# A change to a kernel

A Trainium2 kernel in raw Bass. Each change is traced through the code before it is run; then its result is given, and at the end why.

## The inputs

From the reference program:

~~~python
kernel_name = 'mk_adj_resnorm_d4_adj_r2_6f4469'
~~~

The reference program's inputs, by name, type and shape:

~~~text
x: float32 [8, 1024, 128]
adj: int32 [8, 1024, 1024]
L0_gnn_W: float32 [256, 128]
L0_gnn_b: float32 [128]
L1_gnn_W: float32 [128, 128]
L1_gnn_b: float32 [128]
L1_gnn_a: float32 [256]
L2_gnn_W: float32 [128, 128]
L2_gnn_a: float32 [256, 1]
L3_gnn_att_W: float32 [128, 128]
L3_gnn_W0: float32 [128, 128]
L3_gnn_b0: float32 [128]
L3_gnn_W1: float32 [128, 128]
L3_gnn_b1: float32 [128]
~~~

## The kernel

This version passes the check below. Parts that the changes do not touch are left out, as marked.

~~~python
import concourse.bass as bass
from concourse import mybir
from contextlib import ExitStack
F32 = mybir.dt.float32
BF16 = mybir.dt.bfloat16
F32R = mybir.dt.float32r
I32 = mybir.dt.int32
U32 = mybir.dt.uint32
ALU = mybir.AluOpType
ACT = mybir.ActivationFunctionType
AX = mybir.AxisListType
P = 128
SAMPLES = 25
NEG_SLOPE = 0.2
EPS = 1e-5
GROUP = 4
PARTS = 3
HALF = 4
RING = 3
LOWEST = -3.0e38
MASKED = 1000.0
GATHERED = (18, 18)
GATHERED_FIRST = 13
LATE = 6
PAUSE = 256
PAUSED = 1
PICKED = (SAMPLES - GATHERED[0], SAMPLES - GATHERED[1])
PICKS = PICKED[0] + PICKED[1]
MADE_BY = ("AA", "DA", "AA", "AA", "DD", "DA", "AA", "DD", "DA", "DD", "DD", "AA", "AA", "DD")
BESIDE = (1, 5, 6, 8, 13)
PICKED_FIRST = SAMPLES - GATHERED_FIRST
X_PARTS = 2
CHUNKS = 2
RSQRT_GUESS = float(0x5f3759df)
THIRD = 0.375 ** 0.5
class Signal:
    def __init__(self, ctx, nc, name, per, unit=1, ahead=0, first=None):
        self.sem = ctx.enter_context(nc.semaphore(name))
        self.per, self.unit, self.ahead = per, unit, ahead
        self.extra = 0 if first is None else first - per
    def at(self, b, k):
        extra = 0 if isinstance(b, int) and b == 0 else self.extra
        return b * (self.per * self.unit) + (k + self.ahead + extra) * self.unit
    def raised_by(self, instruction):
        return instruction.then_inc(self.sem, self.unit)
class Steps:
    def __init__(self, eng):
        self.settle = eng.drain
    def done(self, instruction):
        pass
    def link(self, instruction):
        self.settle()
FIRST_TILES = 12
FIRST_POOL = {3: 0, 7: 1, 10: 2, 12: 3, 14: 4, 17: 5, 20: 6, 23: 7}
FIRST_LISTS = 11
FIRST_FEEDS = {7: 0, 13: 1}
FEED_PLACE = {0: 0, 1: 1, 2: 2, 3: 7}
FEED = {0: (1, 2), 1: (1, 3), 2: (2, 0), 3: (2, 1)}
SIDE = {"layer 0": [("keys", 1, 1)],
        "gat 1": [("members", 1, 1)],
        "gat 1 heads": [("keys", 1, 2), ("pool", 1, 0)],
        "gat 2": [("members", 1, 2)],
        "gat 2 heads": [("keys", 1, 3), ("pool", 1, 1)],
        "attention": [("pool", 1, 2)],
        "tile 2": [("pool a", 1, 3)],
        "tile 3": [("pool b", 1, 3)],
        "tile 4": [("members a", 1, 3)],
        "tile 5": [("members b", 1, 3)],
        "tile 6": [("members c", 1, 3)],
        "steps": [("pool", 1, 4), ("keys", 2, 0), ("members", 2, 0)],
        "last step": [("pool", 1, 5)],
        "half": [("pool", 1, 6)],
        "end": [("pool", 1, 7)]}
def gathered_slots(b, t):
    return GATHERED_FIRST if isinstance(b, int) and b == 0 else GATHERED[t // HALF]
def gathered_up_to(b, t):
    return sum(gathered_slots(b, i) for i in range(t % RING, t + 1, RING))
def chunks_made(engine, q, c=0):
    return sum(by.count(engine) for by in MADE_BY[:q]) + (MADE_BY[q][:c].count(engine) if c else 0)
def half_and_slot(b, q):
    if isinstance(b, int) and b == 0:
        return divmod(q, PICKED_FIRST)
    return (0, q) if q < PICKED[0] else (1, q - PICKED[0])
def wanted(b, q):
    h, slot = half_and_slot(b, q)
    return 2 * (gathered_slots(b, h * HALF) + slot) + 1
def late_rows(t):
    return LATE if t == 7 else 0
def tops(b):
    return -(-gathered_slots(b, 0) // 8) * 8
def ring_tiles(i, tiles):
    return len(range(i, tiles, RING))
def exists(b, ahead, graphs, in_loop):
    return in_loop or b + ahead < graphs
def build_graph_layers(nc, x, adj, w0, b0, w1, b1, a1, w2, a2, watt, w3a, b3a, w3b, b3b, out):
    B, N, C = x.shape
    T = N // P
    PAIRS = T // 2
    G = N // GROUP
    GP = P // GROUP
    LOOPED = B - 2
    TOP = tops(1)
    assert C == P and T == 2 * HALF and LOOPED % 2 == 0
    x_rows = x.rearrange("b n c -> (b n) c")
    x_tiles = x.rearrange("b (t p) c -> b p t c", p=P)
    out_tiles = out.rearrange("b (t p) c -> b p t c", p=P)
    adj_tiles = adj.rearrange("b (t p) m -> b t p m", p=P)
    with ExitStack() as ctx:
        def sb(name, shape, dt=F32):
            return ctx.enter_context(nc.sbuf_tensor(name, shape, dt))
        def ps(name, shape, dt=F32):
            return ctx.enter_context(nc.psum_tensor(name, shape, dt))
        def signal(name, per, unit=1, ahead=0, first=None):
            return Signal(ctx, nc, name, per, unit, ahead, first)
        ident = sb("ident", [P, P])
        ident_masked = sb("ident_masked", [P, P], BF16)
        minus_one = sb("minus_one", [P, 1])
        plus_one = sb("plus_one", [P, 1])
        minus_count = sb("minus_count", [P, PICKED[0]])
        pack_w = sb("pack_w", [P, HALF, P], BF16)
        group_bits = sb("group_bits", [P, 2, 2 * P], BF16)
        packed_t = sb("packed_t", [P, 2, 2, P], BF16)
        group_key = sb("group_key", [P, G])
        w0_sb = sb("w0_sb", [P, 2, P])
        bias_parts = sb("bias_parts", [PARTS, 4, 1, P], BF16)
        ones_bf = sb("ones_bf", [PARTS, P], BF16)
        gat_w1 = sb("gat_w1", [P, P])
        gat_wt0 = sb("gat_wt0", [P, P])
        gat_a = [sb(f"gat_a{l}", [P, 2]) for l in range(2)]
        gat_srow = [sb(f"gat_srow{l}", [P, 2, P]) for l in range(2)]
        b1_row = sb("b1_row", [1, P])
        b1_col = sb("b1_col", [P, 1])
        score_bias = sb("score_bias", [P, 2])
        neg_score_bias = sb("neg_score_bias", [P, 2])
        watt_sb = sb("watt_sb", [P, P])
        w3_sb = [sb(f"w3_sb{l}", [P, P]) for l in range(2)]
        count_through = sb("count_through", [P, P], BF16)
        count_rest = sb("count_rest", [P, P], BF16)
        count_all = sb("count_all", [P, P], BF16)
        adj_in = sb("adj_in", [P, 2, N], I32)
        adj_bf = sb("adj_bf", [P, 2, N], BF16)
        adj_less_1 = sb("adj_less_1", [P, 2, N], BF16)
        adj_t = [sb(f"adj_t{i}", [P, T, N], BF16) for i in range(2)]
        degree = [sb(f"degree{i}", [P, T]) for i in range(2)]
        isolated = [sb(f"isolated{i}", [P, T]) for i in range(2)]
        connected = [sb(f"connected{i}", [P, T]) for i in range(2)]
        pool_floor = [sb(f"pool_floor{i}", [P, T]) for i in range(2)]
        keys = sb("keys", [P, 2, G])
        top_keys = sb("top_keys", [P, 2, TOP])
        top_int = sb("top_int", [P, 2, TOP], I32)
        top_base = sb("top_base", [P, 2, TOP], I32)
        top_bit = sb("top_bit", [P, GROUP, 2, TOP], I32)
        members = keys[:, :, 0:GROUP * TOP].rearrange("p i (g k) -> p i g k", g=GROUP)
        top_members = sb("top_members", [P, 2, TOP])
        missing = sb("missing", [P, 2, max(GATHERED)])
        row_base = sb("row_base", [P, 1])
        row_f = sb("row_f", [P, 2, max(GATHERED)])
        rows = sb("rows", [P, T, max(GATHERED)], U32)
        gathered = sb("gathered", [P, RING, max(GATHERED) * C])
        pause = sb("pause", [P, -(-max(GATHERED) // (4 * PAUSED)), PAUSE], BF16)
        running = sb("running", [P, T, N // 2], BF16)
        hot = [sb(f"hot{c}", [P, T // CHUNKS, N // 2], F32R) for c in range(CHUNKS)]
        x_parts = [sb(f"x_part{i}", [P, T, C], F32R) for i in range(X_PARTS)]
        best_t = sb("best_t", [P, N])
        pooled = sb("pooled", [P, T, C])
        xs = [sb(f"xs{i}", [P, T, C]) for i in range(2)]
        xt = sb("xt", [P, N])
        row_gain = sb("row_gain", [P, N])
        queries = row_gain
        work = sb("work", [P, 3, N])
        relu_part = work[:, 0, :].rearrange("p (t c) -> p t c", t=T)
        exp_part = work[:, 1, :].rearrange("p (t c) -> p t c", t=T)
        probs_t = sb("probs_t", [P, T, N])
        pooled_t = probs_t[:, 0, :]
        bias_in = work[0:PARTS, 1, P:P + 4 * P].rearrange("p (b a c) -> p b a c", b=4, a=1)
        gat_w = [probs_t[:, 0, 0:P], gat_w1[:, :]]
        gat_wt = [gat_wt0[:, :], probs_t[:, 0, P:2 * P]]
        bias_rest = work[0:PARTS, 2, 0:4 * P].rearrange("p (b a c) -> p b a c", b=4, a=1)
        bias_part = work[0:PARTS, 2, 4 * P:6 * P].bitcast(BF16).rearrange("p (b a c) -> p b a c", b=4, a=1)
        gat_arep = [work[:, 0, l * 2 * P:(l + 1) * 2 * P].rearrange("p (h c) -> p h c", h=2) for l in range(2)]
        b1_rep = work[:, 1, 0:P]
        group_key_i = row_gain[:, 0:G].bitcast(I32)
        values = sb("values", [P, T, C + 1])
        head = xt[:, :].rearrange("p (t c) -> p t c", t=T)
        iso_row = work[0:1, 2, :]
        x_sum = sb("x_sum", [P, 2])
        value_sum = sb("value_sum", [1, C + 1])
        n_nodes = sb("n_nodes", [1, 1])
        top_score = sb("top_score", [P, 2])
        recip_diag = sb("recip_diag", [P, 2, P])
        neg_top = sb("neg_top", [P, 1])
        crest = sb("crest", [P, 1])
        row_shift = sb("row_shift", [P, 1])
        col_shift = sb("col_shift", [P, 1])
        col_gap = sb("col_gap", [P, T])
        col_gain = sb("col_gain", [P, T])
        recip = sb("recip", [P, T])
        neg_max = sb("neg_max", [P, T])
        row_sum = sb("row_sum", [P, T])
        stats = sb("stats", [P, T, 6])
        moments = sb("moments", [P, T, 2])
        rstd = sb("rstd", [P, T])
        spread = sb("spread", [P, T])
        error = sb("error", [P, T])
        offset = sb("offset", [P, T])
        spare = ps("spare", [P, 512])
        packed = ps("packed", [P, 2, G])
        big = ps("big", [P, 4 * 512])
        side = ps("side", [P, N])
        low, high = big[:, 0:N], big[:, N:2 * N]
        low_t = low.rearrange("p (t c) -> p t c", t=T)
        high_t = high.rearrange("p (t c) -> p t c", t=T)
        heads = big[:, :].rearrange("p (t c) -> p t c", t=T)
        side_t = side[:, :].rearrange("p (t c) -> p t c", t=T)
        halves = [slice(0, 512), slice(512, 1024)]
        def pick_bank(b, q):
            if isinstance(b, int) and b == 0:
                return big[:, 0:512] if q % 2 == 1 else spare[:, :]
            return side[:, 512:1024] if q in BESIDE else spare[:, :]
        x_split = signal("x_split", 1)
        count_psum = signal("count_psum", 2 * T)
        count_taken = signal("count_taken", 2 * T)
        hot_made = signal("hot_made", chunks_made("A", PICKS), first=0)
        hot_apart = signal("hot_apart", chunks_made("A", PICKS), first=0)
        hot_ready = signal("hot_ready", chunks_made("D", PICKS), first=2 * PICKED_FIRST * CHUNKS)
        hot_used = signal("hot_used", PICKS * CHUNKS, first=2 * PICKED_FIRST * CHUNKS)
        pick_maxed = signal("pick_maxed", PICKS, first=2 * PICKED_FIRST)
        weights = ctx.enter_context(nc.semaphore("weights"))
        consts = ctx.enter_context(nc.semaphore("consts"))
        counting = ctx.enter_context(nc.semaphore("counting"))
        reps_ready = ctx.enter_context(nc.semaphore("reps_ready"))
        setup_psum = ctx.enter_context(nc.semaphore("setup_psum"))
        setup_done = ctx.enter_context(nc.semaphore("setup_done"))
        adj_loaded = [signal(f"adj_loaded{i}", T, 16, ahead=FIRST_TILES // 2) for i in range(2)]
        x_loaded = [signal(f"x_loaded{i}", 1, 8) for i in range(2)]
        out_stored = signal("out_stored", 1, 16, ahead=1)
        adj_converted = signal("adj_converted", T)
        adj_narrowed = signal("adj_narrowed", T)
        adj_t_ready = [signal(f"adj_t_ready{i}", T // 2, 16) for i in range(2)]
        packed_ready = signal("packed_ready", PAIRS)
        packed_read = signal("packed_read", PAIRS)
        packed_taken = signal("packed_taken", PAIRS, first=0)
        packed_turned = signal("packed_turned", PAIRS, 16, first=0)
        rows_ready = signal("rows_ready", PAIRS)
        late_ring = (T - 1) % RING
        rows_gathered = [signal(f"rows_gathered{i}", gathered_up_to(1, max(range(i, T, RING))) - (i == late_ring) * LATE, 16,
                                first=ring_tiles(i, T) * GATHERED_FIRST - (i == late_ring) * LATE)
                         for i in range(RING)]
        late_gathered = signal("late_gathered", LATE, 16)
        paused = signal("paused", T)
        gathers_begun = ctx.enter_context(nc.semaphore("gathers_begun"))
        loads_begun = ctx.enter_context(nc.semaphore("loads_begun"))
        rows_pooled = signal("rows_pooled", T)
        pooled_turned = signal("pooled_turned", 2)
        pooled_t_ready = signal("pooled_t_ready", 2)
        x_turned = signal("x_turned", 8)
        xt_ready = signal("xt_ready", 8)
        sage_psum = signal("sage_psum", 2)
        iso_turned = signal("iso_turned", 1)
        iso_ready = signal("iso_ready", 1)
        norm_scale = signal("norm_scale", 4)
        x_normed = signal("x_normed", 4, ahead=1)
        x_normed2 = signal("x_normed2", 4)
        cols_psum = signal("cols_psum", 2)
        col_row_psum = signal("col_row_psum", 2)
        col_row_read = signal("col_row_read", 2)
        row_psum = signal("row_psum", 2)
        shifts_ready = signal("shifts_ready", 2)
        row_gain_ready = signal("row_gain_ready", 2)
        value_gain_ready = signal("value_gain_ready", 2)
        z_psum = signal("z_psum", 4)
        z_ready = signal("z_ready", 2)
        sum_psum = signal("sum_psum", 2)
        sum_ready = signal("sum_ready", 2)
        gat_probs = signal("gat_probs", 2 * T)
        gat_heads = signal("gat_heads", 2 * T // 2)
        head_scaled = signal("head_scaled", 4)
        exp_made = signal("exp_made", 4)
        elu_ready = signal("elu_ready", 4)
        q_psum = signal("q_psum", 1)
        q_ready = signal("q_ready", 1)
        xw_psum = signal("xw_psum", 4)
        xw_ready = signal("xw_ready", 4)
# ... lines 284 to 292 left out
        N_CONST = 11 + PICKED[0] + GROUP + HALF - 1
# ... lines 294 to 302 left out
        WEIGHTS_IN = 16 * len(loads)
        @block.sync
        def _(sp):
            def load_adj(b, t, freed=None, count=None):
                source = adj_tiles[b, t]
                if freed is not None:
                    sp.wait_ge(freed.sem, count)
                    sp.sem_inc(loads_begun, 1)
                adj_loaded[t % 2].raised_by(sp.dma_start(adj_in[:, t % 2, :], source))
            def turn(b, slot, t):
                sp.wait_ge(adj_converted.sem, adj_converted.at(b, t + 1))
                sp.sem_inc(loads_begun, 1)
                adj_t_ready[t % 2].raised_by(sp.dma_start_transpose(adj_t[slot][:, :, t * P:(t + 1) * P],
                                                                    adj_bf[:, t % 2, :]))
            def turn_packed(b, pair):
                sp.wait_ge(packed_taken.sem, packed_taken.at(b, pair + 1))
                if not (isinstance(b, int) and b == 1 and pair == 0):
                    sp.sem_inc(loads_begun, 1)
                    sp.wait_ge(packed_read.sem, packed_read.at(b, pair))
                sp.sem_inc(loads_begun, 1)
                packed_turned.raised_by(sp.dma_start_transpose(
                    packed_t[:, :, :, :].rearrange("p h i g -> p (h i) g"),
                    group_bits[:, :, :].rearrange("p h n -> p (h n)")))
            def load_next(b, t):
                load_adj(b, t, adj_converted, adj_converted.at(b, t - 1))
            def load_x(b, slot):
                if not (isinstance(b, int) and b < 2):
                    sp.wait_ge(out_stored.sem, out_stored.at(b - 1, 0))
                sp.dma_start(xs[slot][:, :, :], x_tiles[b]).then_inc(x_loaded[slot].sem, 16)
# ... lines 332 to 389 left out
        def _(pool):
# ... lines 391 to 398 left out
            for bit in range(GROUP):
                nc.gpsimd.affine_select(out=pack_w[:, 0, 0:GP], in_=pack_w[:, 0, 0:GP], compare_op=ALU.not_equal,
                                        fill=float(1 << bit), base=bit, pattern=[[GROUP, GP]],
                                        channel_multiplier=-1).then_inc(consts, 1)
                pool.wait_ge(consts, 6 + bit)
            for j in range(1, HALF):
                nc.gpsimd.tensor_copy(pack_w[:, j, j * GP:(j + 1) * GP], pack_w[:, 0, 0:GP]).then_inc(consts, 1)
            nc.gpsimd.memset(value_sum[:, C:C + 1], float(N)).then_inc(consts, 1)
            nc.gpsimd.memset(n_nodes[:, :], float(N)).then_inc(consts, 1)
            nc.gpsimd.memset(count_all[:, :], 2.0).then_inc(consts, 1)
            nc.gpsimd.memset(plus_one[:, :], 1.0).then_inc(consts, 1)
            for s in range(PICKED[0]):
                nc.gpsimd.memset(minus_count[:, s:s + 1], -float(wanted(1, s))).then_inc(consts, 1)
            steps = (count_through, 1), (count_rest, -1)
            for k, (table, step) in enumerate(steps):
# ... lines 414 to 422 left out
            def gather(b, t):
# ... lines 424 to 433 left out
                for k in range(gathered_slots(b, t)):
                    late = k >= gathered_slots(b, t) - late_rows(t)
                    (late_gathered if late else rows_gathered[t % RING]).raised_by(pool.indirect_dma_start(
                        out=gathered[:, t % RING, k * C:(k + 1) * C], out_offset=None, in_=x_rows,
                        in_offset=bass.IndirectOffsetOnAxis(ap=rows[:, t, k:k + 1], axis=0)))
                    if k % PAUSED == PAUSED - 1:
# ... lines 440 to 448 left out
        def _(act):
            def convert(b, slot, pair, graph, place):
                for t in (2 * pair, 2 * pair + 1):
                    act.wait_ge(adj_loaded[t % 2].sem, adj_loaded[t % 2].at(graph, place + 1))
                    if not (isinstance(b, int) and b == 0 and t < 2):
                        act.wait_ge(adj_t_ready[t % 2].sem, adj_t_ready[t % 2].at(b, t // 2))
                    adj_converted.raised_by(nc.scalar.activation(
                        adj_bf[:, t % 2, :], adj_in[:, t % 2, :], ACT.Copy,
                        accum_out=degree[slot][:, t:t + 1]))
            def narrow(b, t, place):
                act.wait_ge(adj_loaded[t % 2].sem, adj_loaded[t % 2].at(b, place + t // 2 + 1))
                if t >= 2:
                    act.wait_ge(logits_psum.sem, logits_psum.at(b, t - 1))
                adj_narrowed.raised_by(nc.scalar.activation(
                    adj_less_1[:, t % 2, :], adj_in[:, t % 2, :], ACT.Identity, bias=minus_one[:, 0:1]))
            def take_count(b, h, j):
                act.wait_ge(count_psum.sem, count_psum.at(b, T * h + j + 1))
                if j == 0 and not (isinstance(b, int) and b == 0 and h == 0):
                    if h == 0 or isinstance(b, int) and b == 0:
                        act.wait_ge(hot_ready.sem, hot_ready.at(b, h * PICKED_FIRST * CHUNKS))
                        if not (isinstance(b, int) and b < 2):
                            act.wait_ge(hot_made.sem, hot_made.at(b, 0))
# ... lines 471 to 476 left out
            def make_hot(b, q):
                h, s = half_and_slot(b, q)
                s += GATHERED[h] - GATHERED[0]
                per = T // CHUNKS
                for c in range(CHUNKS):
                    if MADE_BY[q][c] != "A":
                        continue
                    act.wait_ge(count_taken.sem, count_taken.at(b, T * h + per * (c + 1)))
                    act.wait_ge(hot_used.sem, hot_used.at(b, CHUNKS * (q - 1) + c + 1))
                    hot_apart.raised_by(nc.scalar.activation(
                        hot[c][:, :, :], running[:, per * c:per * (c + 1), :], ACT.Abs, bias=minus_count[:, s:s + 1]))
# ... lines 488 to 490 left out
            def take_packed(b, pair):
                act.wait_ge(packed_ready.sem, packed_ready.at(b, pair + 1))
                if not (isinstance(b, int) and b == 1 and pair == 0):
                    act.wait_ge(packed_turned.sem, packed_turned.at(b, pair))
                packed_taken.raised_by(nc.scalar.copy(group_bits[:, :, :], packed[:, :, :]))
            def take_fed(b, layer, in_loop):
                ahead, pair = FEED[layer]
                if exists(b, ahead, B, in_loop):
                    take_packed(b + ahead, pair)
            def feed(b, slot, layer, in_loop):
                ahead, pair = FEED[layer]
                if exists(b, ahead, B, in_loop):
                    convert(b + ahead, (slot + ahead) % 2, pair, b, FEED_PLACE[layer])
            def take_xt(b, layer):
                if layer == 0 and not (isinstance(b, int) and b == 0):
                    act.wait_ge(x_normed.sem, x_normed.at(b, 0))
                for h in range(2):
                    act.wait_ge(x_turned.sem, x_turned.at(b, 2 * layer + h + 1))
                    xt_ready.raised_by(nc.scalar.activation(xt[:, halves[h]], low[:, halves[h]], ACT.Copy,
                                                            accum_out=x_sum[:, h:h + 1]))
            def norm_half(b, slot, layer):
                act.wait_ge(norm_scale.sem, norm_scale.at(b, layer + 1))
                for t in range(T // 2, T):
                    if layer == 3 and t == T - 1:
                        act.wait_ge(x_normed.sem, x_normed.at(b, 4))
                    last = nc.scalar.activation(xs[slot][:, t, :], xs[slot][:, t, :], ACT.Identity,
                                                scale=rstd[:, t:t + 1], bias=offset[:, t:t + 1])
                x_normed2.raised_by(last)
            def take_xw(b, step, src):
                for h in range(2):
                    tiles = slice(HALF * h, HALF * h + HALF)
                    act.wait_ge(xw_psum.sem, xw_psum.at(b, 2 * step + h + 1))
                    xw_ready.raised_by(nc.scalar.copy(values[:, tiles, 0:C], src[:, tiles, :]))
# ... lines 524 to 562 left out
            def graph(b, slot, in_loop):
# ... lines 564 to 576 left out
                act.wait_ge(q_psum.sem, q_psum.at(b, 1))
                q_ready.raised_by(nc.scalar.mul(queries[:, :], high, float(C) ** -0.5))
                place = 3 if exists(b, 2, B, in_loop) else 2 if exists(b, 1, B, in_loop) else -2
                for t in range(2):
                    narrow(b, t, place)
                take_xw(b, 0, low_t)
                for t in range(T + 2):
                    if t < T:
# ... lines 585 to 587 left out
                        att_exp.raised_by(nc.scalar.activation(work[:, t % 3, :], (low, high)[t % 2], ACT.Exp,
                                                               bias=neg_max[:, t:t + 1],
                                                               accum_out=row_sum[:, t:t + 1]))
                        if t + 2 < T:
                            narrow(b, t + 2, place)
# ... lines 593 to 615 left out
            def first_feed(b, pair):
                convert(b, b, pair, 0, b * T // 2 + pair - FIRST_TILES // 2)
# ... lines 618 to 651 left out
        def _(pe):
# ... lines 653 to 675 left out
            def spare_counted(b, h):
                pe.wait_ge(count_taken.sem, count_taken.at(b, T * h + T))
            def spare_maxed(b, q):
                pe.wait_ge(pick_maxed.sem, pick_maxed.at(b, q + 1))
            def count(b, slot, h, j):
                if j:
                    pe.wait_ge(count_taken.sem, count_taken.at(b, T * h + j))
                    nc.tensor.matmul(spare[:, :], count_rest[:, :], adj_t[slot][:, j - 1, halves[h]], start=False,
                                     stop=False, skip_group_check=True)
                count_psum.raised_by(nc.tensor.matmul(spare[:, :], count_through[:, :], adj_t[slot][:, j, halves[h]],
                                                      start=(j == 0), stop=(j == T - 1), skip_group_check=True))
            def count_in_two(b, slot, h, j):
                bank = side[:, 0:512] if j % 2 else spare[:, :]
                if j >= 2:
                    pe.wait_ge(count_taken.sem, count_taken.at(b, T * h + j - 1))
                    nc.tensor.matmul(bank, count_rest[:, :], adj_t[slot][:, j - 2, halves[h]], start=False,
                                     stop=False, skip_group_check=True)
                if j >= 1:
                    nc.tensor.matmul(bank, count_all[:, :], adj_t[slot][:, j - 1, halves[h]], start=(j == 1),
                                     stop=False, skip_group_check=True)
                count_psum.raised_by(nc.tensor.matmul(bank, count_through[:, :], adj_t[slot][:, j, halves[h]],
                                                      start=(j == 0), stop=(j >= T - 2), skip_group_check=True))
            def count_first(b, slot):
                for j in range(T):
                    count_in_two(b, slot, 0, j)
            def pick_tiles(b, q, tiles):
                per = T // CHUNKS
                for m in tiles:
                    c = m // per
                    if m % per == 0:
                        if isinstance(b, int) and b == 0:
                            pe.wait_ge(hot_ready.sem, hot_ready.at(b, CHUNKS * q + c + 1))
                        elif MADE_BY[q][c] == "D":
                            pe.wait_ge(hot_ready.sem, hot_ready.at(b, chunks_made("D", q, c) + 1))
# ... lines 710 to 717 left out
            def pick(b, q):
                if q == 0:
                    pe.wait_ge(x_split.sem, x_split.at(b, 1))
                pick_tiles(b, q, range(T))
            def feed(b, slot, layer, in_loop):
                ahead, pair = FEED[layer]
                if exists(b, ahead, B, in_loop):
                    pack(b + ahead, (slot + ahead) % 2, pair)
            def add_bias(dst, i):
                for h in range(2):
                    nc.tensor.matmul(dst[:, HALF * h:HALF * h + HALF, :], ones_bf[:, :],
                                     bias_parts[:, i, :, :].to_broadcast([PARTS, HALF, P]),
                                     start=True, stop=False, skip_group_check=True)
            def project(dst, w, tiles, biased):
                for t in tiles:
                    last = nc.tensor.matmul(dst[:, t, :], xt[:, t * P:(t + 1) * P], w, start=not biased,
                                            stop=True, skip_group_check=True)
                return last
            def turn_x(b, slot, layer):
                for h in range(2):
                    if layer:
                        half_normed = (x_normed, x_normed2)[h]
                        pe.wait_ge(half_normed.sem, half_normed.at(b, layer))
                    for t in range(HALF * h, HALF * h + HALF):
                        last = nc.tensor.transpose(low[:, t * P:(t + 1) * P], xs[slot][:, t, :], ident[:, :])
                    x_turned.raised_by(last)
# ... lines 744 to 873 left out
                def first_step(h, tiles):
                    for m in tiles:
                        last = nc.tensor.matmul(low[:, halves[h]], values[:, m, 0:C], probs_t[:, m, halves[h]],
                                                start=(m == 0), stop=(m == T - 1))
                    return last
# ... lines 879 to 980 left out
        def _(dve):
            steps = Steps(dve)
            done, settle, link = steps.done, steps.settle, steps.link
            def bc(ap, shape):
                return ap.to_broadcast(shape)
            def top_lists(dst, src, count):
                for k in range(0, count, 8):
                    if k:
                        for i in range(2):
                            done(nc.vector.match_replace(out=src[i], in_to_replace=dst[:, i, k - 8:k],
                                                         in_values=src[i], imm_value=0.0))
                        settle()
                    for i in range(2):
                        done(nc.vector.max(dst[:, i, k:k + 8], src[i]))
                    settle()
            def find_keys(b, slot, pair):
# ... lines 997 to 999 left out
                else:
                    dve.wait_ge(packed_turned.sem, packed_turned.at(b, pair + 1))
                nc.vector.tensor_scalar(isolated[slot][:, two], degree[slot][:, two], 0.0, None, ALU.is_equal)
                nc.vector.tensor_scalar(connected[slot][:, two], degree[slot][:, two], 0.0, None, ALU.is_gt)
                nc.vector.tensor_scalar(pool_floor[slot][:, two], degree[slot][:, two], float(SAMPLES), LOWEST,
                                        ALU.is_gt, ALU.mult)
                for i in range(2):
                    if isinstance(b, int) and b == 0:
                        done(nc.vector.scalar_tensor_tensor(out=keys[:, i, :], in0=packed[:, i, :], scalar=0.0,
                                                            in1=group_key[:, :], op0=ALU.is_gt, op1=ALU.mult))
                    else:
                        done(nc.vector.scalar_tensor_tensor(
                            out=keys[:, i, :].rearrange("p (h g) -> p h g", h=2), in0=packed_t[:, :, i, :], scalar=0.0,
                            in1=group_key[:, :].rearrange("p (h g) -> p h g", h=2), op0=ALU.is_gt, op1=ALU.mult))
                settle()
                if isinstance(b, int) and b == 0:
                    packed_read.raised_by(nc.vector.tensor_tensor(keys[:, :, :], keys[:, :, :], packed[:, :, :],
                                                                  ALU.add))
                else:
                    for i in range(2):
                        half_keys = keys[:, i, :].rearrange("p (h g) -> p h g", h=2)
                        last = nc.vector.tensor_tensor(half_keys, half_keys, packed_t[:, :, i, :], ALU.add)
                    packed_read.raised_by(last)
                settle()
                top_lists(top_keys, [keys[:, i, :] for i in range(2)], tops(b))
            def split_keys(b, slot, pair):
                k = tops(b)
                link(nc.vector.tensor_copy(top_int[:, :, 0:k], top_keys[:, :, 0:k]))
                done(nc.vector.tensor_scalar(top_base[:, :, 0:k], top_int[:, :, 0:k], GROUP, 2,
                                             ALU.logical_shift_right, ALU.logical_shift_left))
                for bit in range(GROUP):
                    done(nc.vector.tensor_scalar(top_bit[:, bit, :, 0:k], top_int[:, :, 0:k], bit, 1,
                                                 ALU.logical_shift_right, ALU.bitwise_and))
                settle()
                for bit in range(GROUP):
                    done(nc.vector.scalar_tensor_tensor(out=members[:, :, bit, 0:k], in0=top_base[:, :, 0:k],
                                                        scalar=float(bit), in1=top_bit[:, bit, :, 0:k],
                                                        op0=ALU.subtract, op1=ALU.mult))
                settle()
            def sort_members(b, slot, pair):
                k = tops(b)
                top_lists(top_members, [members[:, i, :, 0:k] for i in range(2)], k)
            def list_rows(b, slot, pair):
                two = slice(2 * pair, 2 * pair + 2)
                n = gathered_slots(b, 2 * pair)
                first = top_members[:, :, 0:n]
                link(nc.vector.scalar_tensor_tensor(out=missing[:, :, 0:n], in0=first, scalar=0.0,
                                                    in1=bc(top_members[:, :, 0:1], [P, 2, n]),
                                                    op0=ALU.is_equal, op1=ALU.mult))
                link(nc.vector.tensor_tensor(row_f[:, :, 0:n], missing[:, :, 0:n], first, ALU.add))
                link(nc.vector.tensor_scalar(row_f[:, :, 0:n], row_f[:, :, 0:n], -1.0, float(N), ALU.mult, ALU.add))
                rows_ready.raised_by(nc.vector.tensor_scalar(rows[:, two, 0:n], row_f[:, :, 0:n], float(N - 1),
                                                             row_base[:, 0:1], ALU.min, ALU.add))
                if pair == PAIRS - 1:
                    dve.wait_ge(rows_ready.sem, rows_ready.at(b, PAIRS))
                    link(nc.vector.tensor_scalar(row_base[:, :], row_base[:, :], float(N), None, ALU.add))
            def find_members(b, slot, pair):
                for stage in (split_keys, sort_members, list_rows):
                    stage(b, slot, pair)
            def pool_tile(b, slot, t):
                ring = rows_gathered[t % RING]
                n = gathered_slots(b, t)
                late = late_rows(t)
                dve.wait_ge(ring.sem, ring.at(b, gathered_up_to(b, t) - late))
                if t == 0 and not (isinstance(b, int) and b == 0):
                    dve.wait_ge(pooled_turned.sem, pooled_turned.at(b, 0))
                rows_of = gathered[:, t % RING, :].rearrange("p (k c) -> p c k", c=C)
                if late and isinstance(b, int) and b == B - 1:
                    early = gathered[:, (t + 1) % RING, 0:C]
                    link(nc.vector.tensor_reduce(early, rows_of[:, :, 0:n - late], AX.X, ALU.max))
                    link(nc.vector.tensor_scalar(early, early, connected[slot][:, t:t + 1],
                                                 pool_floor[slot][:, t:t + 1], ALU.mult, ALU.max))
                    dve.wait_ge(late_gathered.sem, late_gathered.at(b, LATE))
                    link(nc.vector.tensor_reduce(pooled[:, t, :], rows_of[:, :, n - late:n], AX.X, ALU.max))
                    rows_pooled.raised_by(nc.vector.scalar_tensor_tensor(
                        out=pooled[:, t, :], in0=pooled[:, t, :], scalar=connected[slot][:, t:t + 1], in1=early,
                        op0=ALU.mult, op1=ALU.max))
                    return
                if late:
                    dve.wait_ge(late_gathered.sem, late_gathered.at(b, LATE))
                link(nc.vector.tensor_reduce(pooled[:, t, :], rows_of[:, :, 0:n], AX.X, ALU.max))
                rows_pooled.raised_by(nc.vector.tensor_scalar(
                    pooled[:, t, :], pooled[:, t, :], connected[slot][:, t:t + 1], pool_floor[slot][:, t:t + 1],
                    ALU.mult, ALU.max))
            def pool_first_half(b, slot, t):
                ring = rows_gathered[t % RING]
                dve.wait_ge(ring.sem, ring.at(b, gathered_up_to(b, t)))
                done(nc.vector.tensor_reduce(
                    pooled[:, t, 0:C // 2], gathered[:, t % RING, :].rearrange("p (k c) -> p c k", c=C)[
                        :, 0:C // 2, 0:gathered_slots(b, t)], AX.X, ALU.max))
            def pool_second_half(b, slot, t):
                link(nc.vector.tensor_reduce(
                    pooled[:, t, C // 2:C], gathered[:, t % RING, :].rearrange("p (k c) -> p c k", c=C)[
                        :, C // 2:C, 0:gathered_slots(b, t)], AX.X, ALU.max))
                rows_pooled.raised_by(nc.vector.tensor_scalar(
                    pooled[:, t, :], pooled[:, t, :], connected[slot][:, t:t + 1], pool_floor[slot][:, t:t + 1],
                    ALU.mult, ALU.max))
            def side_work(b, slot, place, in_loop):
                stages = {"keys": find_keys, "members": find_members, "pool": pool_tile,
                          "pool a": pool_first_half, "pool b": pool_second_half,
                          "members a": split_keys, "members b": sort_members, "members c": list_rows}
                for stage, ahead, i in SIDE[place]:
                    if exists(b, ahead, B, in_loop):
                        stages[stage](b + ahead, (slot + ahead) % 2, i)
            def split_x(b, slot):
                dve.wait_ge(x_loaded[slot].sem, x_loaded[slot].at(b, 2 - slot))
                if not (isinstance(b, int) and b == 0):
                    dve.wait_ge(hot_used.sem, hot_used.at(b, 0))
                link(nc.vector.tensor_copy(x_parts[0][:, :, :], xs[slot][:, :, :]))
                x_split.raised_by(nc.vector.tensor_tensor(x_parts[1][:, :, :], xs[slot][:, :, :],
                                                          x_parts[0][:, :, :].bitcast(F32), ALU.subtract))
            def make_hot(b, q, chunks=range(CHUNKS)):
                h, s = half_and_slot(b, q)
                per = T // CHUNKS
                for c in chunks:
                    if not (isinstance(b, int) and b == 0) and MADE_BY[q][c] != "D":
                        continue
                    dve.wait_ge(count_taken.sem, count_taken.at(b, T * h + per * (c + 1)))
                    if q or not (isinstance(b, int) and b == 0):
                        dve.wait_ge(hot_used.sem, hot_used.at(b, CHUNKS * (q - 1) + c + 1))
                    hot_ready.raised_by(nc.vector.tensor_scalar(
                        hot[c][:, :, :], running[:, per * c:per * (c + 1), :],
                        float(wanted(b, q)), None, ALU.is_equal))
            def max_pick(b, q):
                h, s = half_and_slot(b, q)
                settle()
                dve.wait_ge(hot_used.sem, hot_used.at(b, CHUNKS * (q + 1)))
                picked = pick_bank(b, q)
                if s == 0:
                    pick_maxed.raised_by(nc.vector.tensor_copy(best_t[:, halves[h]], picked))
                else:
                    pick_maxed.raised_by(nc.vector.tensor_tensor(best_t[:, halves[h]], best_t[:, halves[h]],
                                                                 picked, ALU.max))
            def half_stats(slot, h):
                for t in range(HALF * h, HALF * h + HALF):
                    done(nc.vector.bn_stats(stats[:, t, :], xs[slot][:, t, :]))
            def layer_norm(slot):
                settle()
                for t in range(T):
                    done(nc.vector.bn_aggr(moments[:, t, :], stats[:, t, :]))
                settle()
                link(nc.vector.tensor_scalar(spread[:, :], moments[:, :, 1], EPS, None, ALU.add))
                link(nc.vector.tensor_scalar(rstd[:, :].bitcast(I32), spread[:, :].bitcast(I32), -0.5, RSQRT_GUESS,
                                             ALU.mult, ALU.add))
                link(nc.vector.tensor_tensor(error[:, :], rstd[:, :], rstd[:, :], ALU.mult))
                link(nc.vector.scalar_tensor_tensor(out=error[:, :], in0=error[:, :], scalar=-0.5,
                                                    in1=spread[:, :], op0=ALU.mult, op1=ALU.mult))
                link(nc.vector.scalar_tensor_tensor(out=rstd[:, :], in0=error[:, :], scalar=1.5,
                                                    in1=rstd[:, :], op0=ALU.add, op1=ALU.mult))
                link(nc.vector.tensor_tensor(error[:, :], rstd[:, :], rstd[:, :], ALU.mult))
                link(nc.vector.scalar_tensor_tensor(out=error[:, :], in0=error[:, :], scalar=-THIRD,
                                                    in1=spread[:, :], op0=ALU.mult, op1=ALU.mult))
                link(nc.vector.scalar_tensor_tensor(out=error[:, :], in0=error[:, :], scalar=THIRD * 10 / 3,
                                                    in1=error[:, :], op0=ALU.add, op1=ALU.mult))
                link(nc.vector.scalar_tensor_tensor(out=rstd[:, :], in0=error[:, :], scalar=1.875,
                                                    in1=rstd[:, :], op0=ALU.add, op1=ALU.mult))
                norm_scale.raised_by(nc.vector.scalar_tensor_tensor(
                    out=offset[:, :], in0=moments[:, :, 0], scalar=-1.0, in1=rstd[:, :],
                    op0=ALU.mult, op1=ALU.mult))
                for t in range(T // 2):
                    last = nc.vector.tensor_scalar(xs[slot][:, t, :], xs[slot][:, t, :], moments[:, t, 0:1],
                                                   rstd[:, t:t + 1], ALU.subtract, ALU.mult)
                x_normed.raised_by(last)
            def gat(b, slot, layer, in_loop):
                picks = exists(b, 1, B, in_loop)
                if picks:
                    for q in (0, 1) if layer == 1 else (4, 5):
                        max_pick(b + 1, q)
                side_work(b, slot, f"gat {layer}", in_loop)
                l = layer - 1
                dve.wait_ge(col_row_psum.sem, col_row_psum.at(b, layer))
                col_row_read.raised_by(nc.vector.tensor_reduce(top_score[:, 1:2], high, AX.X, ALU.max))
                dve.wait_ge(row_psum.sem, row_psum.at(b, layer))
                link(nc.vector.tensor_reduce(top_score[:, 0:1], low, AX.X, ALU.max))
                link(nc.vector.tensor_scalar(neg_top[:, :], top_score[:, 1:2], -1.0, neg_score_bias[:, l:l + 1],
                                             ALU.mult, ALU.add))
                dve.wait_ge(cols_psum.sem, cols_psum.at(b, layer))
                cols = side[:, 0:2 * T].rearrange("p (t h) -> p h t", h=2)
                done(nc.vector.tensor_scalar(col_gap[:, :], cols[:, 1, :], score_bias[:, l:l + 1], neg_top[:, 0:1],
                                             ALU.add, ALU.add))
                link(nc.vector.tensor_scalar(crest[:, :], top_score[:, 0:1], neg_top[:, 0:1], 0.0,
                                             ALU.subtract, ALU.max))
                nc.vector.tensor_scalar(row_shift[:, :], crest[:, :], neg_top[:, 0:1], NEG_SLOPE - 1.0,
                                        ALU.add, ALU.mult)
                shifts_ready.raised_by(nc.vector.tensor_scalar(col_shift[:, :], crest[:, :], NEG_SLOPE - 1.0, None,
                                                               ALU.mult))
                dve.wait_ge(row_gain_ready.sem, row_gain_ready.at(b, layer))
                for j in range(T):
                    gat_probs.raised_by(nc.vector.scalar_tensor_tensor(
                        out=probs_t[:, j, :], in0=row_gain[:, :], scalar=col_gain[:, j:j + 1],
                        in1=adj_t[slot][:, j, :], op0=ALU.max, op1=ALU.mult))
                if picks:
                    max_pick(b + 1, 2 if layer == 1 else 6)
                side_work(b, slot, f"gat {layer} heads", in_loop)
                if picks and layer == 1:
                    make_hot(b + 1, 4)
                    max_pick(b + 1, 3)
                if picks and layer == 2:
                    make_hot(b + 1, 7, [0])
                def take_heads(h):
                    tiles = slice(HALF * h, HALF * h + HALF)
                    dve.wait_ge(gat_heads.sem, gat_heads.at(b, (l * T + HALF * h + HALF) // 2))
                    link(nc.vector.reciprocal(recip[:, tiles], heads[:, tiles, C]))
                    head_scaled.raised_by(nc.vector.tensor_tensor(
                        relu_part[:, tiles, :], heads[:, tiles, 0:C],
                        recip[:, tiles].rearrange("p (t a) -> p t a", a=1).to_broadcast([P, HALF, C]), ALU.mult))
                def add_heads(h):
                    tiles = slice(4 * h, 4 * h + 4)
                    dve.wait_ge(head_scaled.sem, head_scaled.at(b, 2 * l + h + 1))
                    link(nc.vector.scalar_tensor_tensor(out=xs[slot][:, tiles, :], in0=relu_part[:, tiles, :],
                                                        scalar=0.0, in1=xs[slot][:, tiles, :],
                                                        op0=ALU.max, op1=ALU.add))
                    dve.wait_ge(elu_ready.sem, elu_ready.at(b, 2 * l + h + 1))
                    link(nc.vector.scalar_tensor_tensor(out=xs[slot][:, tiles, :], in0=exp_part[:, tiles, :],
                                                        scalar=-1.0, in1=xs[slot][:, tiles, :],
                                                        op0=ALU.mult, op1=ALU.add))
                    half_stats(slot, h)
                if picks:
                    for h in range(2):
                        take_heads(h)
                    if layer == 2:
                        make_hot(b + 1, 7, [1])
                    add_heads(0)
                    make_hot(b + 1, 5 if layer == 1 else 8)
                    add_heads(1)
                else:
                    for h in range(2):
                        take_heads(h)
                        add_heads(h)
                layer_norm(slot)
            def graph(b, slot, in_loop):
                flat = xs[slot][:, :, :].rearrange("p t c -> p (t c)")
                side_work(b, slot, "layer 0", in_loop)
                for h in range(2):
                    dve.wait_ge(pooled_turned.sem, pooled_turned.at(b, h + 1))
                    pooled_t_ready.raised_by(nc.vector.tensor_tensor(pooled_t[:, halves[h]], high[:, halves[h]],
                                                                     best_t[:, halves[h]], ALU.max))
                if exists(b, 1, B, in_loop):
                    split_x(b + 1, 1 - slot)
                for h in range(2):
                    dve.wait_ge(sage_psum.sem, sage_psum.at(b, h + 1))
                    link(nc.vector.scalar_tensor_tensor(out=flat[:, halves[h]], in0=low[:, halves[h]], scalar=0.0,
                                                        in1=flat[:, halves[h]], op0=ALU.max, op1=ALU.add))
                    half_stats(slot, h)
                if exists(b, 1, B, in_loop):
# ... lines 1245 to 1254 left out
                for t in range(T + 1):
# ... lines 1256 to 1259 left out
                    if t >= 1:
# ... lines 1261 to 1264 left out
                        diag_ready.raised_by(nc.vector.tensor_scalar(
                            recip_diag[:, (t + 1) % 2, :], ident[:, :], recip[:, t - 1:t], None, ALU.mult))
                    if t == 4 and picks:
                        max_pick(b + 1, 9)
# ... lines 1269 to 1277 left out
                for h in range(2):
                    dve.wait_ge(att_tanh.sem, att_tanh.at(b, 2 + h + 1))
                    link(nc.vector.tensor_tensor(
                        flat[:, halves[h]], flat[:, halves[h]],
                        head[:, HALF * h:HALF * h + HALF, :].rearrange("p t c -> p (t c)"), ALU.add))
                    half_stats(slot, h)
                    if h == 0:
# ... lines 1285 to 1305 left out
            for k in range(PARTS):
# ... lines 1307 to 1309 left out
                if k == 0:
                    last = nc.vector.tensor_scalar(bias_parts[:, :, :, :], bias_part, ident[0:PARTS, 0:1], None,
                                                   ALU.mult)
                else:
                    last = nc.vector.scalar_tensor_tensor(
                        out=bias_parts[:, :, :, :], in0=bias_part, scalar=ident[0:PARTS, k:k + 1],
                        in1=bias_parts[:, :, :, :], op0=ALU.mult, op1=ALU.add)
                settle()
            for stage in (find_keys, find_members):
# ... lines 1319 to 1341 left out
_INS = ['x', 'adj', 'L0_gnn_W', 'L0_gnn_b', 'L1_gnn_W', 'L1_gnn_b', 'L1_gnn_a', 'L2_gnn_W', 'L2_gnn_a',
        'L3_gnn_att_W', 'L3_gnn_W0', 'L3_gnn_b0', 'L3_gnn_W1', 'L3_gnn_b1']
def kernel(**inputs):
# ... lines 1345 to 1350 left out
    for name in _INS:
        a = _np.ascontiguousarray(inputs[name])
        arrays[f"in_{name}_dram"] = a
        args.append(nc.dram_tensor(f"in_{name}_dram", a.shape, _mybir.dt.from_np(a.dtype), kind="ExternalInput").ap())
    out = nc.dram_tensor("out_0_dram", inputs["x"].shape, _mybir.dt.float32, kind="ExternalOutput").ap()
# ... lines 1356 to 1359 left out
~~~

## The check

Each version is built for the chip and then run in the instruction-level simulator with its race detector on. The run must end, and the outputs must be finite and agree with the reference within bounds. A version can fail by a data race, a semaphore race, a deadlock, NaN or inf, wrong values, a read of memory that it has not written, or a refusal by the build. The simulator fills memory that was never written with NaN and refuses most reads of bytes that still belong to an earlier tile.

## Change 1, to the kernel above

~~~diff
--- before.py
+++ after.py
@@ -160,6 +160,7 @@
         pause = sb("pause", [P, -(-max(GATHERED) // (4 * PAUSED)), PAUSE], BF16)
         running = sb("running", [P, T, N // 2], BF16)
         hot = [sb(f"hot{c}", [P, T // CHUNKS, N // 2], F32R) for c in range(CHUNKS)]
+        hot_sum = sb("hot_sum", [P, CHUNKS])
         x_parts = [sb(f"x_part{i}", [P, T, C], F32R) for i in range(X_PARTS)]
         best_t = sb("best_t", [P, N])
         pooled = sb("pooled", [P, T, C])
@@ -1119,7 +1120,7 @@
                         dve.wait_ge(hot_used.sem, hot_used.at(b, CHUNKS * (q - 1) + c + 1))
                     hot_ready.raised_by(nc.vector.tensor_scalar(
                         hot[c][:, :, :], running[:, per * c:per * (c + 1), :],
-                        float(wanted(b, q)), None, ALU.is_equal))
+                        float(wanted(b, q)), None, ALU.is_equal, ALU.add, accum_out=hot_sum[:, c:c + 1]))
             def max_pick(b, q):
                 h, s = half_and_slot(b, q)
                 settle()
~~~

### Trace

1. Hunk 1 adds `hot_sum = sb("hot_sum", [P, CHUNKS])`: F32, 128 partitions, 2 columns, 8 bytes per partition. Hunk 2 alters the Vector engine's `make_hot`. The `tensor_scalar` that writes `hot[c]` from `running` gains `ALU.add` as second op and `accum_out=hot_sum[:, c:c + 1]`. Semaphores, waits and loop bounds keep their form.

2. Space. N=1024, C=128, G=256, TOP=24. Large SBUF items in bytes: `adj_t` 32768, `probs_t` 32768, `gathered` 3·18·128·4 = 27648, `hot` 16384, `work` 12288, `adj_in`, `running`, `x_parts` and `xs` 8192 each, `adj_bf`, `adj_less_1`, `best_t`, `pooled`, `xt` and `row_gain` 4096 each, `values` 4128, `pause` 2560, `keys` 2048, `gat_srow` 2048. With the smaller constants and statistics the printed allocations come to about 205,840. The Trainium skill's SBUF page gives about 208 KiB usable, 212,992 bytes. More than 6,000 bytes remain, so 8 bytes, even rounded up, fit.

3. Operands. The input is `running[:, per * c:per * (c + 1), :]`, BF16 [128, 4, 512]; the output is F32R of the same shape; the accumulator output is F32 [128, 1], all in SBUF. No PSUM is touched. The Trainium skill's VectorE page describes an op that also writes out its accumulator, and its PSUM page names `tensor_scalar` with such an output, so the form exists. The sum is at most 4·512 ones in fp32, which is exact, and the destination is not a narrow dtype.

4. Does the second `ALU.add` with scalar `None` change `hot[c]`? There is no second scalar to add. With an accumulator output, the second op reads as the reduction that folds the 2048 results. The elementwise value stays the 0/1 result of `is_equal`. The Trainium skill does not say how this builder spells the reduction, so a small risk of refusal remains here.

5. Write after write on `hot_sum[:, c]`. On b=0, q=0, c=0 writes column 0 and c=1 writes column 1: different bytes. For q=1, c=0 the wait is `hot_used.at(0, CHUNKS * (q - 1) + c + 1)` = 1. PE reads chunk 0 of pick 0 only after `hot_ready.at(b, CHUNKS * q + c + 1)` = 1, which the first writer raises on completion. The chain writer, `hot_ready`, PE, `hot_used`, Vector orders the second write after the first. The PE line that raises `hot_used` is left out of `pick_tiles`; the wait's count shows its use.

6. Last trip of b=0: q=23, c=1 waits for 2·22+2 = 46, chunk 1 of pick 22. Entering b=1, q=1 has `MADE_BY` "DA", so c=0 is a Vector chunk. It waits for `hot_used` at 48 + 2·0 + 1 = 49, past all 48 uses of b=0, so both old columns are complete.

7. Middle trip on b=1: q=4 is "DD". Chunk 0 was last a Vector chunk at q=1, with q=2 and q=3 made by the other engine. The wait is 48+2·3+1 = 55, which includes PE's use of q=1's chunk. PE waits there on `hot_ready.at(b, chunks_made("D", q, c) + 1)`. Chunk 1 of q=4 waits for 56, which covers every earlier chunk 1. `make_hot(b + 1, 7, [0])` and `[1]` use columns 0 and 1 separately.

8. Does anyone read `hot_sum`? No printed line does, and the omitted lines cannot know the new name, since the diff adds no use there. So neither a stale read nor a read of unwritten bytes arises. The other engine's `make_hot` writes `hot[c]` through `ACT.Abs` and never writes this buffer.

9. Does the accumulator disturb neighbours? The next Vector accumulation users are `tensor_reduce` and `bn_stats`, self-contained instructions with their own outputs. The uOp flop warnings concern sequences that carry state between instructions, and no printed sequence does. `hot_ready` is still raised once per chunk, so its `per` and `first` counts hold. A slower op moves timing only; PE still waits on completion.

10. Forecast: no fault is found. The riskiest new access is the repeated write of `hot_sum[:, c:c + 1]`, closed by `dve.wait_ge(hot_used.sem, hot_used.at(b, CHUNKS * (q - 1) + c + 1))`. The residual doubt is the builder's acceptance of the accumulate form. A pass is expected.

Verdict before the run: it passes the check (chance of passing: 84 in 100).

### Result

The version passed the check. It also gave the right result on a Trainium2 chip.

## Why change 1 passed

A near version failed with a data race:

~~~text
RaceCondition: Single-core race (core 0)
WRITE(hot_sum) without proper synchronization with prior op WRITE(hot_sum) which is DVE instruction #115, but this WRITE is only synchronized with DVE instructions through #113.
Prior Instruction I-7829 : DVE TensorScalarPtr wait:S[count_taken]>=4 out=[dt.float32r@hot0_set:[[2048, 128], [1, 2048]], dt.float32@hot_sum_set:[[1, 128], [1, 1]]] in=[dt.bfloat16@running_set:[[4096, 128], [1, 2048]], 27] op0=AluOpType.is_equal reverse0=False op1=AluOpType.add reverse1=False apply_transpose=False is_tensor_scalar_addr=False is_scalar_tensor_tensor=False is_tensor_tensor_scan=False negate_second_output=False  update:S[hot_ready]++1
[cut]
~~~

From that version to this one:

~~~diff
--- before.py
+++ after.py
@@ -161,5 +161,5 @@
         running = sb("running", [P, T, N // 2], BF16)
         hot = [sb(f"hot{c}", [P, T // CHUNKS, N // 2], F32R) for c in range(CHUNKS)]
-        hot_sum = sb("hot_sum", [P, 1])
+        hot_sum = sb("hot_sum", [P, CHUNKS])
         x_parts = [sb(f"x_part{i}", [P, T, C], F32R) for i in range(X_PARTS)]
         best_t = sb("best_t", [P, N])
@@ -1121,5 +1121,5 @@
                     hot_ready.raised_by(nc.vector.tensor_scalar(
                         hot[c][:, :, :], running[:, per * c:per * (c + 1), :],
-                        float(wanted(b, q)), None, ALU.is_equal, ALU.add, accum_out=hot_sum[:, 0:1]))
+                        float(wanted(b, q)), None, ALU.is_equal, ALU.add, accum_out=hot_sum[:, c:c + 1]))
             def max_pick(b, q):
                 h, s = half_and_slot(b, q)
~~~

The easiest break was two Vector writes of the same accumulator bytes. Inside one `make_hot` the chunk 1 instruction waits for `count_taken` and, when `q` is 0 in the first graph, for nothing on `hot_used`. No wait there covers the chunk 0 instruction just before it.

The near version sent both chunks to `hot_sum[:, 0:1]`. Its message names the prior write, I-7829: output `hot0`, `count_taken` at 4, immediate 27, which is b=0, q=0, c=0. The later write is cut off; likely it is c=1 of the same pick. It was synchronized only through Vector instruction #113, while the prior one was #115. The rule comes from the message: two Vector writes to the same bytes need a synchronization that covers the earlier one, and queue position does not supply it.

Here `accum_out=hot_sum[:, c:c + 1]` with `[P, CHUNKS]` gives each chunk its own column. A column is then rewritten only after the wait that already protects `hot[c]`: `hot_used.at(b, CHUNKS * (q - 1) + c + 1)`. That is 1 for q=1, c=0, and 49 for q=1 of the second graph. In the passing kernel that wait protected `hot[c]`, and `hot_sum` did not exist.

The trace in hindsight. The forecast was right. Step 5 decided it: different columns inside one pick, and the chain through `hot_ready`, PE and `hot_used` between picks. Recounted: 1, 46, 48, 49, 55 and 56 all hold, and the SBUF total comes to 205,844 bytes, in line with "about 205,840". 

Step 5 leaned on the left-out PE line that raises `hot_used`. Step 4 left the builder's acceptance of the accumulate form open; this pass settles it, and the chip run gave the right result. The trace did not say that chunk 0 and chunk 1 of one pick are unordered with each other, so that a shared column would race.

To carry over. When an accumulator output is added to instructions issued per chunk, check that its bytes are split the same way as the main output, so that the wait that frees the main output also covers the accumulator. Back-to-back Vector writes to one shared scratch column race under this check even if nothing reads it.
